# A change to a kernel

A Trainium2 kernel in raw Bass. Each change is traced through the code before it is run; then its result is given, and at the end why.

## The inputs

From the reference program:

~~~python
kernel_name = 'mk_xattn_ffn_d1_seqx_r2_35db0b'
~~~

The reference program's inputs, by name, type and shape:

~~~text
x: float32 [8, 1024, 512]
ctx_1024: float32 [8, 64, 512]
L0_xattn_ln_l_w: float32 [512]
L0_xattn_ln_l_b: float32 [512]
L0_xattn_ln_c_w: float32 [512]
L0_xattn_ln_c_b: float32 [512]
L0_xattn_Wq: float32 [512, 1024]
L0_xattn_Wkv: float32 [512, 2048]
L0_xattn_Wo: float32 [1024, 512]
L0_xattn_bo: float32 [512]
L0_ffn_clip_x: float32 [1]
L0_ffn_clip_down: float32 [1]
L0_ffn_w_gate: float32 [1408, 512]
L0_ffn_w_up: float32 [1408, 512]
L0_ffn_w_down: float32 [512, 1408]
~~~

## The kernel

This version passes the check below. Parts that the changes do not touch are left out, as marked.

~~~python
import numpy as np
import concourse.bass as bass
import concourse.mybir as mybir
from contextlib import ExitStack
fp32 = mybir.dt.float32
fp16 = mybir.dt.float16
bf16 = mybir.dt.bfloat16
i32 = mybir.dt.int32
ALU = mybir.AluOpType
ACT = mybir.ActivationFunctionType
AX = mybir.AxisListType
P = 128
NB, NTOK, D = 8, 1024, 512
SEQ, H, DH = 64, 16, 64
INNER = H * DH
FF = 1408
GT = 512
NG = NB * NTOK // GT
TT = GT // P
DC = D // P
IC = INNER // P
KT = 8
KS = SEQ // KT
FT = FF // P
NCTX = NB * SEQ
EPS = 1e-5
CLIP = 11.0
# ... lines 28 to 40 left out
UNITS = FT + DC
# ... lines 42 to 68 left out
def attention(nc, ctx, sem, keep, vectors, ctx_in, wq, wkv, wo, x_in, w_gate, w_up, w_down, kv_d, fold_d, x1_d, gate_up_q, down_q):
    sb = lambda n, s, d: ctx.enter_context(nc.sbuf_tensor(n, s, d))
    M = sb("M", [P, 2, DC, KT, P], fp16)
    kvb = sb("kvb", [P, 2, 2, IC, SEQ], fp16)
    cT = sb("cT", [P, 2, DC, NCTX], fp16)
    y = sb("y", [P, 2, D], fp32)
    y16 = sb("y16", [P, 2, 2, D], fp16)
    yT = sb("yT", [P, 2, 2, DC, GT], fp16)
    x = sb("x", [P, 4, TT, D], fp32)
    E = sb("E", [P, 2, KT, GT], fp32)
    p16 = sb("p16", [P, PSLOTS, 2, GT], fp16)
    VW = sb("VW", [P, 2, KT, D], fp16)
    esum = sb("esum", [P, GT], fp32)
    rtok = sb("rtok", [P, TT, H], fp32)
    rexp = sb("rexp", [P, TT, H, KS], fp32)
    stage = E[:, 1].rearrange("p t n -> p (t n)").bitcast(fp16).rearrange("p (k a q n) -> p k a q n", k=4, a=2, q=2)
# ... lines 85 to 92 left out
    inv = sb("ffn_row_inv", [P, 2], fp32)
    magic = keep.magic
    cx, cf = E[:, 0, 0:TT], E[:, 0, TT:KT]
# ... lines 96 to 107 stand in the diff
    vec_rows = raw[0:4 * DC, 4 * P:5 * P]
    q_parts_flat = raw[:, 5 * P:6 * P].bitcast(fp16).rearrange("p (a n) -> p a n", a=2)
    bias_rows_sb, bias_sel = rexp[0:H].rearrange("p t h s -> p (t h s)"), p16[:, :, :, :].rearrange("p k a n -> p (k a n)")[:, 2 * DC * INNER:].bitcast(fp32)[:, 0:NCTX]
# ... lines 111 to 117 left out
    SL, SB, SC, WK, WQ, WV, WO = 0, 1, 2, 4, 5, 6, 7
    sc = sb("operand_scales", [P, 2, 8], fp32)
    ccol = sb("context_cols", [P, 2, DC], fp32)
# ... lines 121 to 126 stand in the diff
    po = [ctx.enter_context(nc.psum_tensor(f"po{i}", [P, 512], fp32)) for i in range(2)]
    pd = ctx.enter_context(nc.psum_tensor("pd", [P, 512], fp32))
    x_loaded = [sem(f"x_loaded{i}") for i in range(4)]
    x1_stored = [sem(f"x1_stored{i}") for i in range(4)]
    keys_loaded, values_loaded, kv_stored = sem("keys_loaded"), sem("values_loaded"), sem("kv_stored")
    made, ld_vec, ld_c, ld_w, ld_misc = sem("const_made"), sem("ld_vec"), sem("ld_c"), [[sem(f"ld_w{k}_{c}") for c in range(DC)] for k in range(4)], sem("ld_misc")
    const_turned, step, sig = sem("const_turned"), sem("open_step"), sem("clip_exp")
    c_centred, c_turned, c_hi, c_full, c_lo = sem("c_centred"), sem("c_turned"), sem("c_hi"), sem("c_full"), sem("c_lo")
    w_hi, w_lo = [sem("wk_hi"), sem("wv_hi")], [sem("wk_lo"), sem("wv_lo")]
# ... lines 136 to 139 left out
    spread_in, spread_out, scales = sem("spread_in"), sem("spread_out"), sem("scales")
    qb_ready, qb_split = sem("qb_ready"), sem("qb_split")
    bias_rows, rows_out, bias_all, biases = sem("bias_rows"), sem("rows_out"), sem("bias_all"), sem("biases")
# ... lines 143 to 153 left out
    magic_set, f_loaded, f_step, f_known = sem("magic_set"), sem("f_loaded"), sem("f_step"), sem("f_known")
    f_scaled, f_rounded, f_spilled = sem("f_scaled"), sem("f_rounded"), sem("f_spilled")
    keep.done = dict(scores=scores, m_psum=m_psum, v_psum=v_psum, f_spilled=f_spilled, x1_stored=x1_stored, x1_seen=x1_seen)
    xg = x_in.rearrange("b (j t p) d -> (b j) p t d", j=2, p=P)
    M2 = M[:, :, :, :, :].rearrange("p a c t (w u) -> p a c t w u", w=2)
    fold_units = fold_d.rearrange("a q r t n -> a (q r t) n").rearrange("a (h k p) n -> a k p h n", h=2, p=P)
    last_p16 = yT[:, :, :, :, :].rearrange("p j a c n -> p (j a c n)").rearrange("p (t a n) -> p t a n", t=KT, a=2)
    unit_tiles = lambda u: (2 * u, 2 * u + 1) if u < FT else ()
    unit_size = lambda u: 2 * D if u < FT else FF
    fold_operand = lambda b, kind: kv16[kind][:, 0] if b == 0 else kvb[:, kind]
    scaled_before = lambda u: 2 * min(u, FT) + max(u - FT, 0)
    def probs(g, a, t):
        return last_p16[:, t, a] if g == NG - 1 else p16[:, (KT * g + t) % PSLOTS, a]
# ... lines 167 to 169 left out
        if v > 0:
            eng.wait_ge(s, v)
    def keys_folded_in(s):
# ... lines 173 to 179 stand in the diff
        return po[n % 2][:].rearrange("p (b s) -> p b s", b=NB)
    def on_sync(sp):
        def load_keys(b):
# ... lines 183 to 187 left out
        def store_kv(kind):
            sp.wait_ge(kv_hi[kind], IC)
            sp.wait_ge(kv_lo[kind], IC)
            sp.dma_start(kv_d[:, :, kind].rearrange("b p n -> p b n"),
                         kv16[kind].rearrange("p b a c s -> p b (a c s)")).then_inc(kv_stored, 16)
            sp.wait_ge(kv_stored, 16 * kind + 16)
        def load_opening():
# ... lines 195 to 199 left out
            for c in range(DC):
                sp.dma_start(wq32[:, c], wq_of[:, c]).then_inc(ld_w[1][c], 16)
            for c in range(DC):
                sp.dma_start(wk32[:, c], wkv_of[0][:, c]).then_inc(ld_w[0][c], 16)
# ... lines 204 to 206 left out
            sp.dma_start(keep.bo[:], bo.rearrange("(a n) -> a n", a=1).broadcast_to((P, D))).then_inc(ld_misc, 16)
            sp.dma_start(keep.clips[:, 0:1], clip_x.rearrange("(a n) -> a n", a=1).broadcast_to((P, 1))).then_inc(ld_misc, 16)
            sp.dma_start(keep.clips[:, 1:2], clip_down.rearrange("(a n) -> a n", a=1).broadcast_to((P, 1))).then_inc(ld_misc, 16)
            for c in range(DC):
                sp.dma_start(wv32[:, c], wkv_of[1][:, c]).then_inc(ld_w[2][c], 16)
# ... lines 212 to 214 left out
        def turn(g, t):
            sp.wait_ge(y_lo, 4 * g + t + 1)
            if t == 0:
                wait(sp, scores, 8 * (g - 1))
            sp.dma_start_transpose(yT[:, g % 2, :, :, t * P:(t + 1) * P].rearrange("p a c n -> p (a c) n"),
                                   y16[:, t % 2].rearrange("p a n -> p (a n)")).then_inc(y_turned[t % 2], 16)
# ... lines 221 to 231 left out
            for a in range(2):
                sp.dma_start(VW[:, a], fold_d[a].rearrange("q r t n -> (q r) t n")).then_inc(fold_loaded, 16)
        def load_unit(u):
# ... lines 235 to 241 stand in the diff
                    sp.dma_start(raw[:, k * D:(k + 1) * D], src).then_inc(f_loaded, 16)
            else:
                sp.dma_start(raw[:], w_down.rearrange("(c p) i -> c p i", p=P)[u - FT]).then_inc(f_loaded, 16)
# ... lines 245 to 249 left out
            else:
                sp.dma_start(down_q.rearrange("(c p) i -> c p i", p=P)[u - FT], quant[:]).then_inc(f_spilled, 16)
        def store_x1(g):
# ... lines 253 to 262 stand in the diff
            load_x(g)
        load_keys(1)
        store_kv(1)
        for s in range(STEPS):
            if 1 < s <= UNITS + 1:
                spill_unit(s - 2)
            if 1 <= s <= UNITS:
                load_unit(s - 1)
            if s + 1 < NG:
                turn(s + 1, 0)
                turn(s + 1, 1)
            if 4 <= s + 2 < NG:
                load_x(s + 2)
            if s + 1 < NG:
                turn(s + 1, 2)
                turn(s + 1, 3)
# ... lines 279 to 285 left out
            if bv is not None and bv + 1 < NB:
                load_values(bv + 1)
            if bv is not None and 1 <= bv and bv + 1 < NB:
# ... lines 289 to 291 left out
    def on_gpsimd(pool):
        do = Counter(pool, made)
        do(nc.gpsimd.memset(keep.ident32[:], 0.0))
        do(nc.gpsimd.affine_select(out=keep.ident32[:], in_=keep.ident32[:], compare_op=ALU.not_equal, fill=1.0,
                                   base=0, pattern=[[-1, P]], channel_multiplier=1))
        do(nc.gpsimd.memset(keep.head_rows[:], 1.0))
        do(nc.gpsimd.affine_select(out=keep.head_rows[:], in_=keep.head_rows[:], compare_op=ALU.is_ge, fill=0.0,
                                   base=0, pattern=[[1, P]], channel_multiplier=-KS))
        do(nc.gpsimd.affine_select(out=keep.head_rows[:], in_=keep.head_rows[:], compare_op=ALU.is_ge, fill=0.0,
                                   base=KS - 1, pattern=[[-1, P]], channel_multiplier=KS))
        nc.gpsimd.memset(magic[:, 0:1], MAGIC).then_inc(magic_set, 1)
        nc.gpsimd.memset(magic[:, 1:2], -MAGIC).then_inc(magic_set, 1)
# ... lines 304 to 308 left out
        def bias(g, t):
            pool.wait_ge(ln_y, 4 * g + t + 1)
            nc.gpsimd.tensor_tensor(x[:, g % 4, t], x[:, g % 4, t], keep.bo[:], ALU.add).then_inc(x_biased, 1)
        def add_up(g, t):
            pool.wait_ge(exps, 8 * g + t + 1)
            if t == 1:
                wait(pool, dens, g)
                nc.gpsimd.tensor_tensor(esum[:], E[:, g % 2, 0], E[:, g % 2, 1], ALU.add).then_inc(sums, 1)
# ... lines 317 to 323 stand in the diff
                                      cT[:, a, c].rearrange("p (b t s) -> p b s t", b=NB, s=KS)).then_inc(c_ordered, 1)
        pool.wait_ge(ld_misc, 48)
        for t in range(TT):
            bias(0, t)
        for s in range(NG):
            more = s + 1 < NG
            for t in range(1, KT):
# ... lines 331 to 333 left out
            if 1 <= s <= UNITS:
                round_unit(s - 1)
    def on_scalar(act):
        def high_y(g, t):
            act.wait_ge(ln_y, 4 * g + t + 1)
            wait(act, y_turned[t % 2], 32 * g + 16 * (t // 2))
            nc.scalar.activation(y16[:, t % 2, 0], y[:, t % 2], ACT.Copy).then_inc(y_hi, 1)
        def fold_key(b, u):
            act.wait_ge(m_psum, 8 * b + u + 1)
            nc.scalar.activation(M2[:, 0, u // 2, :, u % 2, :], ring[u % 4][:].rearrange("p (t u) -> p t u", t=KT),
                                 ACT.Copy, scale=mcol[:, u // 2:u // 2 + 1]).then_inc(m_hi, 1)
# ... lines 345 to 349 left out
        def fold(s, u):
            if keys_folded_in(s) is not None:
                fold_key(keys_folded_in(s), u)
            elif values_folded_in(s) is not None:
                fold_value(values_folded_in(s), u)
        def cap(g, t):
            act.wait_ge(scores, 8 * g + t + 1)
            if g % 2 == 1:
                act.wait_ge(fold_spilled[t // 2], 32 * ((g - 1) // 2) + 32)
# ... lines 359 to 366 stand in the diff
            act.wait_ge(capped, 8 * g + t + 1)
            nc.scalar.activation(E[:, g % 2, t], E[:, g % 2, t], ACT.Relu, scale=-1.0, bias=keep.bounds[:, 0:1]).then_inc(floored, 1)
        def exp(g, t):
            act.wait_ge(floored, 8 * g + t + 1)
            nc.scalar.activation(E[:, g % 2, t], E[:, g % 2, t], ACT.Exp, bias=keep.bounds[:, 1:2]).then_inc(exps, 1)
# ... lines 372 to 378 stand in the diff
            else:
                wait(act, outs, 4 * (g - 1) if t < PSLOTS - KT else 4 * g)
            nc.scalar.activation(probs(g, 0, t), E[:, g % 2, t], ACT.Copy).then_inc(prob_hi, 1)
# ... lines 382 to 386 left out
        def scale_unit(u):
            act.wait_ge(f_known, u + 1)
            for k in range(2) if u < FT else range(1):
                part = slice(k * D, (k + 1) * D) if u < FT else slice(0, FF)
                nc.scalar.activation(raw[:, part], raw[:, part], ACT.Identity, scale=inv[:, k:k + 1], bias=magic[:, 0:1]).then_inc(f_scaled, 1)
        def weight_high(kind, chunks):
            for c in chunks:
# ... lines 394 to 400 stand in the diff
            act.wait_ge(kv_ready[kind], n + 1)
            nc.scalar.activation(half_of(kind, 0, n), pair_product(n), ACT.Copy).then_inc(kv_hi[kind], 1)
        def q_high(n):
            if n == 0:
                act.wait_ge(scales, 3)
            act.wait_ge(q_turned, n + 1)
            nc.scalar.activation(keep.wqT16[:, 0, n, :], ring[n % 4][:], ACT.Copy, scale=sc[:, 0, WQ:WQ + 1]).then_inc(q_hi, 1)
        def wo_high():
# ... lines 409 to 414 stand in the diff
            nc.scalar.activation(cT[:, 0, c, :], ring[c][:], ACT.Identity, scale=ccol[:, 0, c:c + 1], bias=ccol[:, 1, c:c + 1]).then_inc(c_hi, 1)
            nc.scalar.activation(cf[:, c], ring[c][:], ACT.Identity, scale=ccol[:, 0, c:c + 1], bias=ccol[:, 1, c:c + 1]).then_inc(c_full, 1)
# ... lines 417 to 423 stand in the diff
        q_high(1)
# ... lines 425 to 446 stand in the diff
                exp(s, t)
# ... lines 448 to 460 stand in the diff
    def on_vector(dve):
        def norm_stats(g):
# ... lines 463 to 471 left out
        def norm_rstd(g):
            base = LN_STEPS * g + 2 * TT
            dve.wait_ge(ln_step, base)
            nc.vector.tensor_scalar(rv[:], mv[:, :, 1], 1.0 + EPS, EPS * EPS, ALU.mult, ALU.add).then_inc(ln_step, 1)
# ... lines 476 to 479 left out
        def norm_rows(g, t):
            wait(dve, y_lo, 4 * g + t - 1)
            nc.vector.tensor_scalar(y[:, t % 2], x[:, g % 4, t], mv[:, t, 0:1], rs[:, t:t + 1], ALU.subtract, ALU.mult).then_inc(ln_y, 1)
        def low_y(g, t):
            dve.wait_ge(y_hi, 4 * g + t + 1)
            nc.vector.tensor_tensor(y16[:, t % 2, 1], y[:, t % 2], y16[:, t % 2, 0], ALU.subtract).then_inc(y_lo, 1)
        def fold_key(b, u):
            dve.wait_ge(m_hi, 8 * b + u + 1)
            nc.vector.scalar_tensor_tensor(M2[:, 1, u // 2, :, u % 2, :], ring[u % 4][:].rearrange("p (t u) -> p t u", t=KT),
                                           mcol[:, u // 2:u // 2 + 1], M2[:, 0, u // 2, :, u % 2, :], ALU.mult, ALU.subtract).then_inc(m_lo, 1)
# ... lines 490 to 498 left out
        def invert(g):
            dve.wait_ge(dens, g + 1)
            nc.vector.reciprocal(rtok[:].rearrange("p t h -> p (t h)"), pd[:, 0:TT * H]).then_inc(rdens, 1)
            dve.wait_ge(rdens, 2 * g + 1)
            nc.vector.tensor_copy(rexp[:], rtok[:].rearrange("p t (h a) -> p t h a", a=1).broadcast_to((P, TT, H, KS))).then_inc(rdens, 1)
        def divide(g, t):
            if t == 0:
                dve.wait_ge(rden_turned, g + 1)
            dve.wait_ge(exps, 8 * g + t + 1)
            nc.vector.tensor_tensor(E[:, g % 2, t], E[:, g % 2, t], pd[:], ALU.mult).then_inc(prob, 1)
        def low(g, t):
            dve.wait_ge(prob_hi, 8 * g + t + 1)
            nc.vector.tensor_tensor(probs(g, 1, t), E[:, g % 2, t], probs(g, 0, t), ALU.subtract).then_inc(prob_lo, 1)
        def take(g, t):
# ... lines 513 to 516 left out
            nc.vector.tensor_tensor_reduce(xt, po[t % 2][:], xt, keep.out_scale[:], -3e38,
                                           ALU.add, ALU.max, row[:, 2:3]).then_inc(outs_taken, 1)
# ... lines 519 to 525 left out
        def unit_range(u):
            dve.wait_ge(f_loaded, 16 * (2 * min(u + 1, FT) + max(u + 1 - FT, 0)))
            if u < FT:
                scale = keep.row_scale[:, :, :].rearrange("p w t -> p (w t)")[:, 2 * u:2 * u + 2]
                src = raw[:, 0:2 * D].rearrange("p (t d) -> p t d", t=2)
            else:
                scale, src = keep.down_scale[:, u - FT:u - FT + 1], raw[:]
            n = 2 if u < FT else 1
            nc.vector.tensor_reduce(scale, src, AX.X, ALU.max, apply_absolute_value=True).then_inc(f_step, 1)
            dve.wait_ge(f_step, 2 * u + 1)
            nc.vector.tensor_scalar(scale, scale, 1.0 / QMAX, None, ALU.mult).then_inc(f_step, 1)
            dve.wait_ge(f_step, 2 * u + 2)
            wait(dve, f_scaled, scaled_before(u))
            nc.vector.reciprocal(inv[:, 0:n], scale).then_inc(f_known, 1)
# ... lines 540 to 543 left out
        do = Counter(dve, step)
        spreads = [0]
        def spread(k0, k1):
            for k in range(k1 - k0):
                ins = nc.vector.tensor_scalar(diag[:, k], keep.ident32[:], amax[:, k0 + k:k0 + k + 1], None, ALU.mult)
            ins.then_inc(spread_in, 1)
        def largest(k0, k1):
            n = k1 - k0
            spreads[0] += 1
            dve.wait_ge(spread_out, spreads[0])
            do(nc.vector.tensor_reduce(reach[:, k0:k1], misc[:, 0:n * P].rearrange("p (k n) -> p k n", k=n), AX.X, ALU.max))
# ... lines 555 to 561 left out
        def weight_scale(k, w32, loaded):
            for c in range(DC):
                if k != WO or c == 0:
                    dve.wait_ge(loaded[c], 16)
                nc.vector.tensor_reduce(wmax[:, k - WK, c:c + 1], w32[:, c], AX.X, ALU.max, apply_absolute_value=True).then_inc(step, 1)
# ... lines 567 to 575 stand in the diff
            k = (WK, WV)[kind]
            dve.wait_ge(w_hi[kind], c + 1)
            nc.vector.scalar_tensor_tensor(w16[kind][:, 1, c], (wk32, wv32)[kind][:, c], sc[:, 0, k:k + 1], w16[kind][:, 0, c],
                                           ALU.mult, ALU.subtract).then_inc(w_lo[kind], 1)
        def kv_low(kind, n):
            dve.wait_ge(kv_hi[kind], n + 1)
            nc.vector.tensor_tensor(half_of(kind, 1, n), pair_product(n), half_of(kind, 0, n), ALU.subtract).then_inc(kv_lo[kind], 1)
        def q_low(n):
            dve.wait_ge(q_hi, n + 1)
            nc.vector.scalar_tensor_tensor(keep.wqT16[:, 1, n, :], ring[n % 4][:], sc[:, 0, WQ:WQ + 1], keep.wqT16[:, 0, n, :],
                                           ALU.mult, ALU.subtract).then_inc(q_lo, 1)
        def wo_low(k):
            dve.wait_ge(o_hi, k + 1)
            nc.vector.scalar_tensor_tensor(keep.wo16[:, 1, 2 * k:2 * k + 2], wo32[:, 2 * k:2 * k + 2], sc[:, 0, WO:WO + 1],
                                           keep.wo16[:, 0, 2 * k:2 * k + 2], ALU.mult, ALU.subtract).then_inc(o_lo, 1)
        def vectors_known():
            do(nc.vector.memset(ones[:], 1.0))
            do(nc.vector.memset(q_parts_flat, 0.0))
            do(nc.vector.memset(keep.bounds[:, 0:1], 2 * CLIP))
            do(nc.vector.memset(keep.bounds[:, 1:2], -CLIP))
            dve.wait_ge(made, 2)
            do(nc.vector.tensor_reduce(keep.own_row[:], keep.ident32[:].rearrange("p (h s) -> p s h", s=KS), AX.X, ALU.add))
            dve.wait_ge(const_turned, 2)
            do(nc.vector.tensor_scalar(keep.head_cols[:], misc[:, 4 * DC:4 * DC + H], 1.0 / PROB_GAIN, None, ALU.mult))
            do(nc.vector.tensor_copy(cols[:].rearrange("p k c -> p (k c)"), misc[:, 0:4 * DC]))
            do(nc.vector.tensor_reduce(amax[:, 0:4], cols[:], AX.X, ALU.max, apply_absolute_value=True))
            spread(0, 4)
            largest(0, 4)
            do(nc.vector.tensor_tensor(reach[:, SC:SC + 1], reach[:, SC:SC + 1], reach[:, SC + 1:SC + 2], ALU.add))
# ... lines 605 to 607 left out
            nc.vector.tensor_scalar(ccol[:].rearrange("p k c -> p (k c)"), cols[:, 2:4, :].rearrange("p k c -> p (k c)"), sc[:, 0, SC:SC + 1],
                                    CTX_GAIN, ALU.mult, ALU.mult).then_inc(scales, 1)
        def context_norm():
# ... lines 611 to 615 left out
            do(nc.vector.tensor_scalar(cr[:, 2], cmv[:, :, 1], EPS, None, ALU.add))
# ... lines 617 to 620 left out
        def split_q_bias():
            dve.wait_ge(qb_ready, 1)
            do(nc.vector.tensor_scalar(tmp[:, 0:1], sc[:, 0, WQ:WQ + 1], sc[:, 0, SB:SB + 1], Q_BIAS_GAIN, ALU.mult, ALU.mult))
            do(nc.vector.tensor_scalar(qb[:], pd[:, 0:IC], tmp[:, 0:1], None, ALU.mult))
            rows = (slice(0, 64), slice(64, 128))
            at = (slice(0, IC * H, H + 1), slice(IC, IC * H, H + 1))
            for h in range(2):
                do(nc.vector.tensor_copy(q_parts_flat[rows[h], 0, at[h]], qb[rows[h], :]))
                nc.vector.tensor_tensor(q_parts_flat[rows[h], 1, at[h]], qb[rows[h], :], q_parts_flat[rows[h], 0, at[h]],
                                        ALU.subtract).then_inc(qb_split, 1)
        def score_scales():
            do(nc.vector.tensor_tensor(tmp[:, 1:2], sc[:, 1, WQ:WQ + 1], sc[:, 1, SC:SC + 1], ALU.mult))
            do(nc.vector.tensor_tensor(tmp[:, 1:2], tmp[:, 1:2], sc[:, 1, WK:WK + 1], ALU.mult))
            do(nc.vector.tensor_scalar(keep.score_scale[:], tmp[:, 1:2], sc[:, 1, SL:SL + 1],
# ... lines 635 to 653 stand in the diff
                                       ALU.mult, ALU.mult))
            nc.vector.reciprocal(keep.out_unscale[:], keep.out_scale[:]).then_inc(out_known, 1)
            dve.wait_ge(sig, 1)
            do(nc.vector.tensor_scalar(keep.clips[:], keep.clips[:], 1.0, None, ALU.add))
            do(nc.vector.reciprocal(keep.clips[:], keep.clips[:]))
            do(nc.vector.tensor_scalar(keep.clips[:], keep.clips[:], 1.0 / QMAX, None, ALU.mult))
# ... lines 660 to 665 stand in the diff
            dve.wait_ge(c_full, c + 1)
            nc.vector.tensor_tensor(cT[:, 1, c, :], cf[:, c], cT[:, 0, c, :], ALU.subtract).then_inc(c_lo, 1)
# ... lines 668 to 720 stand in the diff
        for s in range(NG):
# ... lines 722 to 749 stand in the diff
            if more:
                if s > 0:
                    take(s - 1, 1)
                for u in FOLD_AFTER[1]:
                    fold(s, u)
                if ahead:
                    norm_rstd(s + 2)
                if s > 0:
# ... lines 758 to 768 stand in the diff
        divide(last, 1)
        low(last, 0)
        take(last - 1, 2)
        for t in range(2, KT):
            divide(last, t)
            low(last, t - 1)
            if t == 5:
                take(last - 1, 3)
        low(last, KT - 1)
# ... lines 778 to 783 left out
    def on_tensor(pe):
        def ring_free(s, t):
            if s == 0:
                pe.wait_ge(m_lo, 4 + t + 1)
            elif keys_folded_in(s - 1) is not None:
                pe.wait_ge(m_lo, 8 * keys_folded_in(s - 1) + 4 + t + 1)
            elif values_folded_in(s - 1) is not None:
# ... lines 791 to 806 left out
        def denominators(g):
            pe.wait_ge(sums, 7 * g + 7)
            wait(pe, prob, 8 * g)
            for t in range(TT):
                ins = nc.tensor.matmul(pd[:, t * H:(t + 1) * H], esum[:, t * P:(t + 1) * P], keep.head_cols[:], start=True, stop=True)
            ins.then_inc(dens, 1)
        def turn_back(g):
            pe.wait_ge(rdens, 2 * g + 2)
            for t in range(TT):
                ins = nc.tensor.transpose(pd[:, t * P:(t + 1) * P], rexp[:, t].rearrange("p h s -> p (h s)"), keep.ident32[:])
            ins.then_inc(rden_turned, 1)
        def fold_keys(b, c):
            u = 2 * c
            kb = fold_operand(b, 0)
            if c == 0 and b > 0:
                pe.wait_ge(keys_loaded, 16 * b)
            if c >= 2:
                pe.wait_ge(m_lo, 8 * b + u - 2)
            elif b == 0:
                pe.wait_ge(kv_lo[0], IC)
                pe.wait_ge(q_lo, IC)
            else:
                pe.wait_ge(capped, 8 * (2 * b - 1) + 4 + u + 2)
            w = slice(c * P, (c + 1) * P)
            for q in range(IC):
                for n, (i, j) in enumerate(SPLITS):
                    for h in range(2):
                        at = slice(64 * h, 64 * h + 64)
                        out = ring[(u + h) % 4][:].rearrange("p (t q s) -> p t q s", t=KT, q=IC)[:, :, q, :]
                        ins = nc.tensor.matmul(out, keep.wqT16[at, i, q, w],
                                               kb[at, j, q, :].rearrange("p (t s) -> p t s", t=KT),
                                               start=(n == 0), stop=(n == 2), tile_position=(64 * h, 0))
                        if q == IC - 1 and n == 2:
                            ins.then_inc(m_psum, 1)
        def fold_values(b, k):
# ... lines 842 to 845 left out
            if k == 0 and b == 0:
                pe.wait_ge(kv_lo[1], IC)
# ... lines 848 to 852 left out
            for n, (i, j) in enumerate(SPLITS):
                for h in range(2):
                    at = slice(64 * h, 64 * h + 64)
# ... lines 856 to 868 left out
        def output(g, t, between):
            if t == 0:
                pe.wait_ge(fold_loaded, 32 * (g // 2 + 1))
            if g == 0 and t < 2:
                pe.wait_ge(kv_lo[1], IC)
            wait(pe, outs_taken, 4 * g + t - 1)
            w = slice(t * P, (t + 1) * P)
            for k in range(KT):
                if t == 0:
                    pe.wait_ge(prob_lo, 8 * g + k + 1)
                ins = split_products(nc, po[t % 2][:], probs(g, 0, k)[:, w], probs(g, 1, k)[:, w], VW[:, 0, k], VW[:, 1, k],
                                     k == 0, k == KT - 1)
                if k == 1 and t in (1, 2):
                    between(t - 1)
            ins.then_inc(outs, 1)
        spreads = [0]
        def spread(n):
            spreads[0] += 1
            pe.wait_ge(spread_in, spreads[0])
            for k in range(n):
                ins = nc.tensor.matmul(misc[:, k * P:(k + 1) * P], ones[:], diag[:, k], start=True, stop=True)
            ins.then_inc(spread_out, 1)
        def product(kind, n):
            if n >= 2:
                pe.wait_ge(kv_lo[kind], n - 1)
            elif kind == 1:
                pe.wait_ge(kv_lo[0], IC - 1 + n)
            if n == 0 and kind == 1:
                pe.wait_ge(c_ordered, 2 * DC)
            w = slice(n * P, (n + 1) * P)
            for c in range(DC):
                if n == 0:
                    pe.wait_ge(c_lo, c + 1)
                    pe.wait_ge(w_hi[kind], c + 1)
                    pe.wait_ge(w_lo[kind], c + 1)
                ins = split_products(nc, po[n % 2][:], w16[kind][:, 0, c, w], w16[kind][:, 1, c, w], (cT, cTv)[kind][:, 0, c, :], (cT, cTv)[kind][:, 1, c, :],
                                     c == 0, c == DC - 1)
            ins.then_inc(kv_ready[kind], 1)
        def project_bias(n):
            for c in range(DC):
# ... lines 909 to 925 stand in the diff
            else:
                pe.wait_ge(q_lo, n - 3)
# ... lines 928 to 931 left out
        nc.tensor.transpose(misc[:, 4 * DC:4 * DC + H], keep.head_rows[:], keep.ident32[0:H, 0:H]).then_inc(const_turned, 1)
        pe.wait_ge(ld_vec, 64)
        nc.tensor.transpose(misc[:, 0:4 * DC], vec_rows, keep.ident32[0:4 * DC, 0:4 * DC]).then_inc(const_turned, 1)
# ... lines 935 to 984 stand in the diff
                else:
                    turn_back(s)
# ... lines 987 to 994 stand in the diff
            output(NG - 1, t, lambda k: None)
    return on_sync, on_gpsimd, on_scalar, on_vector, on_tensor
def ffn(nc, ctx, sem, keep, gate_up_q, down_q, x1_d, h_d, out):
    sb = lambda n, s, d: ctx.enter_context(nc.sbuf_tensor(n, s, d))
# ... lines 999 to 1011 left out
    magic = keep.magic
# ... lines 1013 to 1032 left out
    scales_ready, magic_set, ones_set = sem("scales_ready"), sem("warm"), sem("ones_set")
# ... lines 1034 to 1050 left out
    def fetch(sp):
        sp.wait_ge(done["f_spilled"], 16 * FT)
        sp.wait_ge(done["m_psum"], 8 * NB)
        sp.wait_ge(done["v_psum"], 8 * NB)
        for k in range(2):
            sp.dma_start_transpose((wg, wu)[k], gate_up_q[k * FF:(k + 1) * FF]).then_inc(w_turned[k], 16)
        sp.wait_ge(done["scores"], KT * NG)
        for g in range(2):
            sp.dma_start(xa[g], x1_d[g]).then_inc(a_loaded[g], 16)
    do = [0]
# ... lines 1061 to 1073 left out
        do[0] = c.n
# ... lines 1075 to 1078 left out
    keep.fetch, keep.range_of_rows, keep.centre = fetch, range_of_rows, centre
    def on_sync(sp):
# ... lines 1081 to 1083 left out
        def turn_weights(k):
            sp.wait_ge(done["f_spilled"], 16 * UNITS)
            sp.dma_start_transpose(wd, down_q).then_inc(w_turned[2], 16)
        def turn(g):
            sp.wait_ge(x_rounded, g)
            wait(sp, ups, FT * (g - 1))
            for t in range(TT):
                sp.dma_start_transpose(xqT[:, g % 2, :, t * P:(t + 1) * P], xq[:, t]).then_inc(x_turned[g % 2], 16)
# ... lines 1092 to 1124 left out
    def on_gpsimd(pool):
        nc.gpsimd.memset(one[:, 9:10], 0.0).then_inc(magic_set, 1)
        pool.wait_ge(magic_set, 1)
        nc.gpsimd.partition_all_reduce(one[:, 10:11], one[:, 9:10], P, bass.bass_isa.ReduceOp.max).then_inc(magic_set, 1)
# ... lines 1129 to 1133 left out
        for q in range(NG):
            slot = (2 + q) % 4
            pool.wait_ge(r_loaded[slot], 16 * (q // 4) + 16)
            for t in range(TT):
                pool.wait_ge(down_taken, 4 * q + t + 1)
                nc.gpsimd.tensor_tensor(xa[slot][:, t], xa[slot][:, t], sg[:, t], ALU.add).then_inc(added, 1)
    def on_scalar(act):
# ... lines 1141 to 1144 left out
        act.wait_ge(magic_set, 1)
        nc.scalar.activation(one[:, 11:12], one[:, 9:10], ACT.Silu)
        for t in range(TT):
            act.wait_ge(x_turned0, t + 1)
            nc.scalar.activation(xqT[:, 0, :, t * P:(t + 1) * P], pu[t][:].rearrange("p (c n) -> p c n", c=DC),
                                 ACT.Identity, bias=magic[:, 1:2]).then_inc(x_kept0, 1)
# ... lines 1151 to 1154 left out
        for q in range(NG):
# ... lines 1156 to 1158 left out
            for m in range(FT):
                nc.scalar.activation(hb[:, slot, m], hb[:, slot, m], ACT.Identity, scale=hscale[:, m:m + 1], bias=magic[:, 0:1]).then_inc(h_scaled, 1)
    def on_vector(dve):
# ... lines 1162 to 1165 left out
        nc.vector.tensor_reduce(one[:, 0:1], far[:], AX.X, ALU.max).then_inc(range_in, 1)
# ... lines 1167 to 1170 left out
        for t in range(TT):
            nc.vector.tensor_scalar(xa[0][:, t], xa[0][:, t], rowq[:, t:t + 1], QMAX, ALU.mult, ALU.min).then_inc(x_step, 1)
            dve.wait_ge(x_step, TT + 2 * t + 1)
            nc.vector.tensor_scalar(xa[0][:, t], xa[0][:, t], -QMAX - 1.0, MAGIC, ALU.max, ALU.add).then_inc(x_step, 1)
# ... lines 1175 to 1178 left out
        def round_x(g, part):
# ... lines 1180 to 1188 left out
            if part == 2:
# ... lines 1190 to 1192 left out
                nc.vector.tensor_scalar(xq[:], xa[j], MAGIC, MAGIC, ALU.add, ALU.subtract).then_inc(x_rounded, 1)
# ... lines 1194 to 1198 left out
        def reach(g, i):
            dve.wait_ge(hs, FT * g + i + 1)
            nc.vector.tensor_reduce(hmax_g[:, i:i + 1], hb[:, HOME[g], i], AX.X, ALU.max, apply_absolute_value=True).then_inc(reaches, 1)
# ... lines 1202 to 1219 left out
        nc.vector.tensor_reduce(one[:, 1:2], hmax[:], AX.X, ALU.max).then_inc(range_in, 1)
# ... lines 1221 to 1244 left out
    def on_tensor(pe):
        def up(g, i):
            n = FT * g + i
            at = slice(i * P, (i + 1) * P)
# ... lines 1249 to 1291 left out
def program(nc, x, ctx_in, ln_l_w, ln_l_b, ln_c_w, ln_c_b, wq, wkv, wo, bo, clip_x, clip_down, w_gate, w_up, w_down, out):
    with ExitStack() as ctx:
        sb = lambda n, s, d: ctx.enter_context(nc.sbuf_tensor(n, s, d))
        keep = Kept()
        keep.ident32 = sb("ident32", [P, P], fp32)
        keep.head_cols = sb("head_cols", [P, H], fp32)
        keep.head_rows = sb("head_rows", [H, P], fp32)
        keep.own_row = sb("own_row", [P, KS], fp32)
        keep.bo = sb("bo", [P, D], fp32)
        keep.clips = sb("clips", [P, 2], fp32)
        keep.row_scale = sb("row_scale", [P, 2, FT], fp32)
        keep.score_bias = sb("score_bias", [P, NCTX // KS], fp32)
        keep.score_scale = sb("score_scale", [P, 1], fp32)
        keep.bounds = sb("score_bounds", [P, 2], fp32)
        keep.out_scale = sb("out_scale", [P, 1], fp32)
        keep.out_unscale = sb("out_unscale", [P, 1], fp32)
        keep.rows = sb("x1_rows", [P, NG * TT, 4], fp32)
        keep.down_scale = sb("down_scale", [P, DC], fp32)
        keep.magic = sb("magic", [P, 2], fp32)
        keep.rowq = sb("rowq", [P, NG * TT], fp32)
        keep.rtmp = sb("rtmp", [P, NG * TT], fp32)
        keep.rvar = sb("rvar", [P, NG * TT], fp32)
        keep.far = sb("far", [P, NG * TT], fp32)
        keep.one = sb("one", [P, 12], fp32)
        keep.w = sb("w", [P, 3, FT * D], bf16)
        halves = keep.w[:, :, :].rearrange("p k n -> p (k n)").bitcast(fp16)
        keep.wqT16 = halves[:, 0:2 * IC * D].rearrange("p (a c n) -> p a c n", a=2, c=IC)
        keep.wo16 = halves[:, 2 * IC * D:4 * IC * D].rearrange("p (a c n) -> p a c n", a=2, c=IC)
# ... lines 1320 to 1325 left out
        with ExitStack() as signals:
            sem = lambda n: signals.enter_context(nc.semaphore(n))
# ... lines 1328 to 1374 left out
~~~

## The check

Each version is built for the chip and then run in the instruction-level simulator with its race detector on. The run must end, and the outputs must be finite and agree with the reference within bounds. A version can fail by a data race, a semaphore race, a deadlock, NaN or inf, wrong values, a read of memory that it has not written, or a refusal by the build. The simulator fills memory that was never written with NaN and refuses most reads of bytes that still belong to an earlier tile. The race detector takes semaphore waits and drains, with what follows from them, as order. Queue order serves between TensorE's matmuls and transposes, except in the row-tile case below; on another engine it does not order a compute instruction's write after an earlier compute instruction's read, whatever the distance. It also counts as data races, when nothing orders them, two engines on one PSUM bank and 32-partition quadrant, reads included; two matmuls from different row tiles of one tiling mode into one bank and quadrant; and two Pool instructions in which different Q7 cores both read or both write the same 16 partitions, the cores being counted from each operand's start partition. A wait on an engine's compute instruction covers its earlier compute instructions. Most reads of SBUF or PSUM bytes last written under another tensor's name are refused, padding included.

## Change 1, to the kernel above

~~~diff
--- before.py
+++ after.py
@@ -96,12 +96,12 @@
     wide = lambda half: half.rearrange("p (c n) -> p c n", c=DC)
     wk32 = wide(M[:, :, :, :, :].rearrange("p a c t u -> p (a c t u)").bitcast(fp32))
     wq32 = wide(x[:, 2:4].rearrange("p g t d -> p (g t d)"))
-    wv32, wo32 = wide(E[:, 1].rearrange("p t n -> p (t n)")), E[:, 0]
+    wv32, wo32 = wide(E[:, 1].rearrange("p t n -> p (t n)")), E[:, 1]
     halves16 = lambda flat: flat.rearrange("p (a c n) -> p a c n", a=2, c=DC)
     parts16 = lambda flat: flat.rearrange("p (b a c s) -> p b a c s", b=NB, a=2, c=IC)
     vw_flat = VW[:, :, :, :].rearrange("p a t n -> p (a t n)")
     p_flat = p16[:, :, :, :].rearrange("p k a n -> p (k a n)")[:, 0:2 * DC * INNER]
-    w16 = [halves16(vw_flat), halves16(M[:, :, :, :, :].rearrange("p a c t u -> p (a c t u)"))]
+    w16 = [halves16(vw_flat), halves16(E[:, 0].rearrange("p t n -> p (t n)").bitcast(fp16))]
     cTv = yT[:, 1]
     kv16 = [parts16(p_flat), parts16(vw_flat)]
     diag = raw[:, 0:4 * P].rearrange("p (k n) -> p k n", k=4)
@@ -121,6 +121,7 @@
     mcol = sb("key_cols", [P, DC], fp32)
     qb = sb("q_bias", [P, IC], fp32)
     tmp = sb("scale_tmp", [P, 4], fp32)
+    warm = sb("table_warm", [P, 1], fp32)
     wmax = sb("weight_max", [P, 4, DC], fp32)
     misc = ctx.enter_context(nc.psum_tensor("misc", [P, 512], fp32))
     ring = [ctx.enter_context(nc.psum_tensor(f"ring{i}", [P, 512], fp32)) for i in range(4)]
@@ -173,7 +174,11 @@
         return (s - 1) // 2 + 1 if s >= 1 and s % 2 == 1 and s + 1 < NG else None
     def values_folded_in(s):
         return s // 2 if s % 2 == 0 and s < NG else None
-    FOLD_AFTER = ((0, 1, 2, 3), (), (4, 5, 6, 7), ())
+    def highs_beside(s, t):
+        if s == 1:
+            return ((), (), (), (0, 1), (2,), (3, 4), (5,), (6, 7))[t]
+        return (t + 2,) if s > 1 and t < 6 else ()
+    FOLD_AFTER = ((0, 1, 2, 3), (4, 5, 6, 7), (), ())
     def half_of(kind, a, n):
         return kv16[kind][:, :, a, n, :]
     def pair_product(n):
@@ -235,7 +240,7 @@
             wait(sp, f_rounded, u)
             if u == 0:
                 sp.wait_ge(out_known, 1)
-                sp.wait_ge(biases, 2)
+                sp.wait_ge(biases, 1)
             if u < FT:
                 for k, n in enumerate(unit_tiles(u)):
                     src = (w_gate, w_up)[n // FT].rearrange("(t p) d -> t p d", p=P)[n % FT]
@@ -253,10 +258,12 @@
             sp.wait_ge(x1_seen, g + 1)
             sp.dma_start(x1_d[g], x[:, g % 4]).then_inc(x1_stored[g % 4], 16)
         load_opening()
-        sp.wait_ge(c_lo, DC)
+        turn(0, 0)
+        turn(0, 1)
+        sp.wait_ge(w_lo[1], DC)
         sp.dma_start(wo32, wo.rearrange("(c p) n -> p c n", p=P)).then_inc(ld_w[3][0], 16)
-        for t in range(TT):
-            turn(0, t)
+        turn(0, 2)
+        turn(0, 3)
         store_kv(0)
         sp.wait_ge(q_lo, IC)
         for g in range(2, 4):
@@ -317,7 +324,7 @@
             else:
                 pool.wait_ge(sums, 7 * g + t - 1)
                 nc.gpsimd.tensor_tensor(esum[:], esum[:], E[:, g % 2, t], ALU.add).then_inc(sums, 1)
-        pool.wait_ge(c_lo, DC)
+        pool.wait_ge(w_lo[0], DC)
         for a in range(2):
             for c in range(DC):
                 nc.gpsimd.tensor_copy(cTv[:, a, c].rearrange("p (b s t) -> p b s t", b=NB, s=KS),
@@ -359,8 +366,8 @@
             else:
                 wait(act, prob_lo, 8 * (g - 2) + t + 1)
             k = 8 * (g // 2) + t
-            if t == 0 and g in (0, 2):
-                act.wait_ge(biases, g // 2 + 1)
+            if t == 0 and g == 0:
+                act.wait_ge(biases, 1)
             nc.scalar.activation(E[:, g % 2, t], ring[t % 4][:], ACT.Relu, scale=keep.score_scale[:],
                                  bias=keep.score_bias[:, k:k + 1]).then_inc(capped, 1)
         def floor(g, t):
@@ -372,7 +379,7 @@
         def high(g, t):
             act.wait_ge(prob, 8 * g + t + 1)
             if g == 0 and t == 0:
-                act.wait_ge(bias_rows, 2)
+                act.wait_ge(bias_rows, 1)
                 act.wait_ge(kv_stored, 16)
             if g == NG - 1:
                 act.wait_ge(scores, KT * NG)
@@ -394,7 +401,7 @@
                 if c == 0:
                     act.wait_ge(scales, (2, 4)[kind])
                 if c == 0 and kind == 1:
-                    act.wait_ge(w_lo[0], DC)
+                    act.wait_ge(c_lo, DC)
                 nc.scalar.activation(w16[kind][:, 0, c], (wk32, wv32)[kind][:, c], ACT.Copy,
                                      scale=sc[:, 0, (WK, WV)[kind]:(WK, WV)[kind] + 1]).then_inc(w_hi[kind], 1)
         def kv_high(kind, n):
@@ -409,6 +416,8 @@
             act.wait_ge(scales, 5)
             for k in range(DC):
                 nc.scalar.activation(keep.wo16[:, 0, 2 * k:2 * k + 2], wo32[:, 2 * k:2 * k + 2], ACT.Copy, scale=sc[:, 0, WO:WO + 1]).then_inc(o_hi, 1)
+        act.wait_ge(magic_set, 2)
+        nc.scalar.activation(warm[:], magic[:, 0:1], ACT.Identity)
         act.wait_ge(scales, 1)
         for c in range(DC):
             act.wait_ge(c_turned, c + 1)
@@ -417,7 +426,6 @@
         weight_high(0, range(DC))
         act.wait_ge(ld_misc, 48)
         nc.scalar.activation(keep.clips[:], keep.clips[:], ACT.Exp, scale=-1.0).then_inc(sig, 1)
-        act.wait_ge(magic_set, 2)
         kv_high(0, 0)
         kv_high(0, 1)
         q_high(0)
@@ -425,22 +433,23 @@
         for n in range(2, IC):
             kv_high(0, n)
             q_high(n)
-            if n >= 4:
-                weight_high(1, (n - 4,))
+            if 3 <= n < 7:
+                weight_high(1, (n - 3,))
+            if n in (3, 4, 6, 7):
+                high_y(0, {3: 0, 4: 1, 6: 2, 7: 3}[n])
         for n in range(IC):
             kv_high(1, n)
             if n < 4:
-                high_y(0, n)
-            if n == 3:
+                fold_key(0, 2 * n)
+                fold_key(0, 2 * n + 1)
+            if n == 5:
                 wo_high()
-        for u in range(8):
-            fold_key(0, u)
         for s in range(NG):
             more = s + 1 < NG
             for t in range(KT):
                 cap(s, t)
-                if s > 0 and t < 6:
-                    high(s - 1, t + 2)
+                for k in highs_beside(s, t):
+                    high(s - 1, k)
                 floor(s, t)
                 if more and t % 2 == 1:
                     high_y(s + 1, t // 2)
@@ -448,13 +457,13 @@
             for t in range(TT):
                 for u in FOLD_AFTER[t]:
                     fold(s, u)
-                if t == 0 and 1 <= s <= UNITS:
+                if t == 1 and 1 <= s <= UNITS:
                     scale_unit(s - 1)
                 if s == 0 and t == 1:
                     rescale(0)
                 if more and t == 1:
                     rescale(s + 1)
-                if t >= 2:
+                if t >= 2 and s > 0:
                     high(s, t - 2)
         for t in range(2, KT):
             high(NG - 1, t)
@@ -567,9 +576,9 @@
             do.n += DC
             dve.wait_ge(step, do.n)
             do(nc.vector.tensor_reduce(amax[:, k:k + 1], wmax[:, k - WK], AX.X, ALU.max))
-            spread(k, k + 1)
         def weight_known(k):
-            largest(k, k + 1)
+            if k in (WK, WO):
+                largest(k, k + 1)
             operand_scale(k, k + 1, KV_TOP if k in (WK, WV) else OPER_TOP).then_inc(scales, 1)
             dve.wait_ge(scales, {WK: 2, WQ: 3, WV: 4, WO: 5}[k])
         def weight_low(kind, c):
@@ -635,19 +644,12 @@
                                        -(DH ** -0.5) * 2.0 ** OPER_TOP / (LN_GAIN * CTX_GAIN * KEY_GAIN), ALU.mult, ALU.mult))
             do(nc.vector.tensor_scalar(tmp[:, 2:3], tmp[:, 1:2], sc[:, 1, SB:SB + 1], -(DH ** -0.5) / (Q_BIAS_GAIN * CTX_GAIN),
                                        ALU.mult, ALU.mult))
-        def bias_rows_out(k):
-            dve.wait_ge(bias_rows, k + 1)
-            at = slice(0, SEQ) if k == 0 else slice(SEQ, NCTX)
-            nc.vector.tensor_copy(bias_rows_sb[:, at], misc[0:H, at]).then_inc(rows_out, 1)
-        def score_biases(k):
-            dve.wait_ge(bias_all, k + 1)
-            b0, b1 = (0, 1) if k == 0 else (1, NB)
-            at, to = slice(SEQ * b0, SEQ * b1), slice(KT * b0, KT * b1)
-            do(nc.vector.tensor_tensor(bias_sel[:, at].rearrange("p (b t s) -> p b t s", t=KT, s=KS),
-                                       misc[:, at].rearrange("p (b t s) -> p b t s", t=KT, s=KS),
-                                       keep.own_row[:].rearrange("p (a c s) -> p a c s", a=1, c=1).broadcast_to((P, b1 - b0, KT, KS)), ALU.mult))
-            do(nc.vector.tensor_reduce(keep.score_bias[:, to], bias_sel[:, at].rearrange("p (n s) -> p n s", s=KS), AX.X, ALU.add))
-            nc.vector.tensor_scalar(keep.score_bias[:, to], keep.score_bias[:, to], tmp[:, 2:3], CLIP, ALU.mult, ALU.add).then_inc(biases, 1)
+        def score_biases():
+            dve.wait_ge(bias_all, 1)
+            do(nc.vector.tensor_tensor(bias_sel[:].rearrange("p (n s) -> p n s", s=KS), misc[:].rearrange("p (n s) -> p n s", s=KS),
+                                       keep.own_row[:].rearrange("p (a s) -> p a s", a=1).broadcast_to((P, NCTX // KS, KS)), ALU.mult))
+            do(nc.vector.tensor_reduce(keep.score_bias[:], bias_sel[:].rearrange("p (n s) -> p n s", s=KS), AX.X, ALU.add))
+            nc.vector.tensor_scalar(keep.score_bias[:], keep.score_bias[:], tmp[:, 2:3], CLIP, ALU.mult, ALU.add).then_inc(biases, 1)
         def output_scales():
             do(nc.vector.tensor_tensor(tmp[:, 3:4], sc[:, 1, WO:WO + 1], sc[:, 1, SC:SC + 1], ALU.mult))
             do(nc.vector.tensor_scalar(keep.out_scale[:], tmp[:, 3:4], sc[:, 1, WV:WV + 1], 1.0 / (PROB_GAIN * CTX_GAIN * VALUE_GAIN),
@@ -660,6 +662,7 @@
         vectors_known()
         context_norm()
         weight_scale(WK, wk32, ld_w[0])
+        spread(WK, WK + 1)
         norm_stats(0)
         weight_known(WK)
         for c in range(DC):
@@ -668,53 +671,55 @@
         for c in range(DC):
             weight_low(0, c)
         weight_scale(WQ, wq32, ld_w[1])
+        weight_scale(WV, wv32, ld_w[2])
+        spread(WQ, WV + 1)
         kv_low(0, 0)
+        largest(WQ, WV + 1)
+        weight_known(WQ)
+        weight_known(WV)
         kv_low(0, 1)
-        weight_known(WQ)
         q_low(0)
         q_low(1)
         kv_low(0, 2)
         q_low(2)
-        weight_scale(WV, wv32, ld_w[2])
-        kv_low(0, 3)
-        q_low(3)
-        weight_known(WV)
-        kv_low(0, 4)
-        q_low(4)
         norm_aggregates(0)
-        kv_low(0, 5)
-        q_low(5)
         norm_rstd(0)
-        for n in range(6, IC):
+        for n in range(3, IC):
             kv_low(0, n)
             q_low(n)
-        norm_rows(0, 0)
-        norm_rows(0, 1)
-        for c in range(DC):
-            weight_low(1, c)
-        kv_low(1, 0)
-        weight_scale(WO, wo32.rearrange("p (c k) n -> p c (k n)", c=DC), ld_w[3])
-        kv_low(1, 1)
-        kv_low(1, 2)
-        low_y(0, 0)
-        norm_rows(0, 2)
-        weight_known(WO)
-        for n in range(3, IC):
-            kv_low(1, n)
-            if n < 6:
-                low_y(0, n - 2)
             if n == 3:
+                norm_rows(0, 0)
+                norm_rows(0, 1)
+            if n == 4:
+                low_y(0, 0)
+            if n == 5:
+                low_y(0, 1)
+                norm_rows(0, 2)
+            if n == 6:
                 norm_rows(0, 3)
+                low_y(0, 2)
+            if n == 7:
+                low_y(0, 3)
             if n >= 4:
-                wo_low(n - 4)
+                weight_low(1, n - 4)
         split_q_bias()
         score_scales()
-        for u in range(8):
-            fold_key(0, u)
-            if u == 3:
-                bias_rows_out(0)
-            if u == 5:
-                score_biases(0)
+        for n in range(IC):
+            kv_low(1, n)
+            if n < 4:
+                fold_key(0, 2 * n)
+                fold_key(0, 2 * n + 1)
+            if n == 3:
+                weight_scale(WO, wo32.rearrange("p (c k) n -> p c (k n)", c=DC), ld_w[3])
+                spread(WO, WO + 1)
+            if n == 4:
+                weight_known(WO)
+            if n == 6:
+                dve.wait_ge(bias_rows, 1)
+                nc.vector.tensor_copy(bias_rows_sb, misc[0:H, :]).then_inc(rows_out, 1)
+        score_biases()
+        for k in range(DC):
+            wo_low(k)
         norm_stats(1)
         norm_aggregates(1)
         norm_rstd(1)
@@ -722,28 +727,29 @@
             more = s + 1 < NG
             ahead = s + 2 < NG
             for t in range(KT):
-                if s > 0 and t < 6:
-                    divide(s - 1, t + 2)
-                if s > 0 and t < 7:
-                    low(s - 1, t + 1)
+                for k in highs_beside(s, t):
+                    divide(s - 1, k)
+                    if k > 0:
+                        low(s - 1, k - 1)
+                if s > 0 and t == 6 + (s == 1):
+                    low(s - 1, KT - 1)
                 if more and t % 2 == 0:
                     norm_rows(s + 1, t // 2)
                 if more and t % 2 == 1:
                     low_y(s + 1, t // 2)
-                if s == 0 and t == 1:
-                    bias_rows_out(1)
-                if s == 0 and t == 3:
-                    score_biases(1)
+                if s == 1 and t == 1:
+                    invert(0)
             if s == 0:
                 output_scales()
-            if 1 <= s <= UNITS:
-                unit_range(s - 1)
             if s > 0:
                 take(s - 1, 0)
             if more:
                 for u in FOLD_AFTER[0]:
                     fold(s, u)
-            invert(s)
+            if s > 0:
+                invert(s)
+            if 1 <= s <= UNITS:
+                unit_range(s - 1)
             if ahead:
                 norm_stats(s + 2)
                 norm_aggregates(s + 2)
@@ -758,11 +764,11 @@
                     take(s - 1, 2)
                 for u in FOLD_AFTER[2]:
                     fold(s, u)
-                divide(s, 0)
                 if s > 0:
+                    divide(s, 0)
                     take(s - 1, 3)
-                divide(s, 1)
-                low(s, 0)
+                    divide(s, 1)
+                    low(s, 0)
         last = NG - 1
         take(last - 1, 1)
         divide(last, 0)
@@ -909,17 +915,17 @@
                 ins = nc.tensor.matmul(pd[:, n:n + 1], wq32[:, c, n * P:(n + 1) * P], cols[:, 1, c:c + 1], start=(c == 0), stop=(c == DC - 1))
             if n == IC - 1:
                 ins.then_inc(qb_ready, 1)
-        def bias_product(k):
-            b0, b1 = (0, 1) if k == 0 else (1, NB)
+        def bias_product():
+            pe.wait_ge(qb_split, 2)
+            pe.wait_ge(scales, 5)
             for n in range(IC):
                 for m, (i, j) in enumerate(SPLITS):
-                    ins = nc.tensor.matmul(misc[0:H, SEQ * b0:SEQ * b1], q_parts_flat[:, i, n * H:(n + 1) * H], kv16[0][:, b0:b1, j, n, :],
+                    ins = nc.tensor.matmul(misc[0:H, :], q_parts_flat[:, i, n * H:(n + 1) * H], kv16[0][:, :, j, n, :],
                                            start=(n == 0 and m == 0), stop=(n == IC - 1 and m == 2))
             ins.then_inc(bias_rows, 1)
-        def bias_expand(k):
-            pe.wait_ge(rows_out, k + 1)
-            at = slice(0, SEQ) if k == 0 else slice(SEQ, NCTX)
-            nc.tensor.matmul(misc[:, at], keep.head_rows[:], bias_rows_sb[:, at], start=True, stop=True).then_inc(bias_all, 1)
+        def bias_expand():
+            pe.wait_ge(rows_out, 1)
+            nc.tensor.matmul(misc[:], keep.head_rows[:], bias_rows_sb, start=True, stop=True).then_inc(bias_all, 1)
         def turn_q(n):
             if n < 4:
                 pe.wait_ge(c_full, n + 1)
@@ -935,50 +941,44 @@
         spread(4)
         for c in range(DC):
             pe.wait_ge(ld_w[1][c], 16)
-        for n in range(4):
-            project_bias(n)
+        project_bias(0)
+        project_bias(1)
         for t in range(TT):
             pe.wait_ge(c_centred, t + 1)
             for c in range(DC):
                 ins = nc.tensor.transpose(ring[c][:, t * P:(t + 1) * P], cx[:, t, c * P:(c + 1) * P], keep.ident32[:])
                 if t == TT - 1:
                     ins.then_inc(c_turned, 1)
-        project_bias(4)
+        project_bias(2)
         spread(1)
-        for n in range(5, IC):
+        for n in range(3, 7):
             project_bias(n)
         product(0, 0)
-        product(0, 1)
         turn_q(0)
         turn_q(1)
-        spread(1)
+        spread(2)
+        project_bias(7)
+        product(0, 1)
         for n in range(2, IC):
             product(0, n)
             turn_q(n)
+        for n in range(IC):
+            product(1, n)
+            if n < 4:
+                fold_keys(0, n)
             if n == 4:
                 spread(1)
-        for n in range(IC):
-            product(1, n)
-            if n == 2:
-                spread(1)
-        for c in range(2):
-            fold_keys(0, c)
-        pe.wait_ge(qb_split, 2)
-        bias_product(0)
-        for c in range(2, 3):
-            fold_keys(0, c)
-        bias_expand(0)
-        for c in range(3, DC):
-            fold_keys(0, c)
+            if n == 5:
+                bias_product()
+        bias_expand()
         for s in range(NG):
             more = s + 1 < NG
             for t in range(KT):
                 score(s, t)
-                if s == 0 and t == 1:
-                    pe.wait_ge(biases, 1)
-                    bias_product(1)
-                if s == 0 and t == 4:
-                    bias_expand(1)
+                if s == 1 and t == 0:
+                    denominators(0)
+                if s == 1 and t == 2:
+                    turn_back(0)
             def between(k):
                 if k == 0:
                     denominators(s)
@@ -987,8 +987,6 @@
             for t in range(TT):
                 if s > 0:
                     output(s - 1, t, between)
-                elif t in (1, 2):
-                    between(t - 1)
                 for u in FOLD_AFTER[t]:
                     fold(s, u)
         for t in range(TT):
~~~

### Trace

Step 1. Hunks in order.
- `wo32` moves from `E[:, 0]` to `E[:, 1]`; `w16[1]` moves from `M` to `E[:, 0]` as fp16.
- New SBUF tensor `warm`, [P, 1] fp32.
- `highs_beside` is new; `FOLD_AFTER` puts units 4..7 after t=1.
- `load_unit(0)` waits `biases` 1, was 2.
- Sync: `turn(0,0)`, `turn(0,1)`, wait `w_lo[1]` 4, load wo, `turn(0,2)`, `turn(0,3)`.
- Pool waits `w_lo[0]`, was `c_lo`.
- `cap` and `high`: `biases` 1, `bias_rows` 1. `weight_high(1)` waits `c_lo`.
- Scalar: warm-up read of `magic`; `weight_high(1)`, `high_y(0)`, `fold_key(0)`, `wo_high` are moved; highs of group 0 go into s=1; `scale_unit` goes to t=1.
- Vector: WQ and WV spread together; `norm_rows`, `weight_low(1)`, `fold_key(0)`, WO work, one `score_biases`, `wo_low`, `invert(0)`, group-0 divides and `unit_range` are moved.
- PE: matching moves of `spread`, `project_bias`, `fold_keys(0)`, a single `bias_product`/`bias_expand`, and `denominators(0)`/`turn_back(0)` in s=1.

Step 2. Space of `w16[1]`. `E[:, 0]` is 8·512 fp32 = 8192 fp16; needed 2·4·1024 = 8192. High chunk c lies on `E[:,0,c]` (cx), low chunk c on `E[:,0,4+c]` (cf). cx is last read by the PE transposes; Scalar waited `c_turned` for all c. cf is read by Vector up to `c_lo`; `act.wait_ge(c_lo, DC)` precedes the first high. Vector's own later write over cf needs more than queue order: it waits `w_hi[kind]`, and Scalar had waited `c_lo` 4 before that. Ordered.

Step 3. End of `w16[1]`: `cap(0, 0)` writes `E[:,0,0]` after `scores` 1, issued by PE after `product(1, 7)`. The wait covers those earlier PE reads.

Step 4. `wo32` over `wv32`. Readers of wv32 are `weight_scale(WV)`, `weight_high(1)` and `weight_low(1)`. `sp.wait_ge(w_lo[1], DC)` covers Vector, and through `w_hi` covers Scalar. Loading is waited by `dve.wait_ge(loaded[c], 16)` in `weight_scale(WO)`; Scalar gets it through `scales` 5.

Step 5. `stage` is also `E[:, 1]`. Could `fold_value` of s=0 overwrite wo32 before `wo_low`? Its body and PE's `o_lo` wait are left out. Scalar runs `high_y(1, 0)` in s=0 first, waiting `ln_y` 5; Vector issues that `norm_rows` after all four `wo_low`. That orders Scalar's writes, and Vector's own follow through `y_hi`.

Step 6. Spread counts. Vector: (0,4), WK, (5,7), WO give `spread_in` 1, 2, 3, 4. PE: `spread(4)`, `spread(1)`, `spread(2)`, `spread(1)`. WQ=5 and WV=6 are adjacent, so `largest(5, 7)` reads `misc[:, 0:256]`, just written. Each new diag write follows the previous `spread_out` wait. `scales` still rises 2, 3, 4, 5.

Step 7. Opening deadlock? Vector does `kv_low(0,0)`, then needs `spread_out` 3; PE does `product(0,0)`, two `turn_q`, `spread(2)`, and its `spread_in` 3 comes before `kv_low(0,0)`. Scalar's `kv_high(0,1)` needs `product(0,1)`, which waits on no `kv_lo`. It moves.

Step 8. n=3..7. Scalar `high_y(0,0)` at 3 meets `norm_rows(0,0)` at Vector's 3. At 4, `low_y(0,0)` and `weight_low(1,0)` find y_hi 1 and w_hi 1. At 6, `high_y(0,2)` wants `y_turned[0]` 16; sync issued `turn(0,0)` after y_lo 1, before its `w_lo[1]` wait. At 7, `weight_low(1,3)` finds w_hi 4 from Scalar's 6. `turn(0,2)` then follows. One y_turned DMA per semaphore is in flight, since y_lo 3 depends on the earlier full 16.

Step 9. Pool's changed wait: cT is written by Scalar and by Vector's `c_lo` instructions, which Vector issues before `weight_low(0, c)`. `w_lo[0]` 4 covers them, and c_full, which Scalar increments after c_hi for each c, was waited by Vector. `cTv` is rewritten by `turn(1, 0)` only after y_lo 5, when Vector has seen every `kv_hi[1]`, hence PE finished.

Step 10. Second product loop. `fold_keys(0,0)` uses ring 0, 1 after `q_lo` 8; c=1 uses 2, 3; c=2 wants m_lo 2, c=3 wants m_lo 4. Vector gives 2 at n=0 and 4 at n=1, both needing only products 0 and 1. `product(1,2)` wants kv_lo[1] 1. M no longer holds `w16[1]`; wk32's readers finished at `w_lo[0]`, which PE waited. Any hidden writer of `mcol` is not judged.

Step 11. WO: Vector's n=3 makes `spread_in` 4, PE spreads at n=4 and Vector's n=4 consumes it. Scalar's `wo_high` at n=5 and PE's `bias_product` at n=5 both wait `scales` 5, so the misc read by `largest` is over. Vector copies rows at n=6, after product 5; PE expands after `rows_out` 1.

Step 12. Shapes: `rexp[0:H]` is [16, 4·16·8 = 512]; the output is one 2 KiB bank. `misc` viewed as [P, 64, 8] times `own_row` broadcast to 64 gives `score_bias` [P, 64]. It is one PSUM input, legal for Vector. `bias_sel` lies past fp16 8192 of p16, beyond `kv16[0]`. The values equal the former two halves.

Step 13. The reduced waits: `q_parts_flat` and diag in `raw` are finished before `biases` 1, so `load_unit(0)` is safe. `high(0,0)` waits `bias_rows` 1, after all `fold_keys(0)` and `bias_product` reads of p16, plus `kv_stored` 16. wq32 is overwritten after `q_lo` 8, and `project_bias(7)` is issued before `turn_q(7)`.

Step 14. Group 0 in s=1. PE: score 0, `denominators(0)`, scores 1, 2, `turn_back(0)`. Vector at t=1: `low_y(2,0)` needs Scalar's `cap(1,1)`, hence score(1,1), issued earlier; then `invert(0)` gives rdens 2. pd was last read by `split_q_bias`, covered by `qb_split` 2. rexp's PE read was closed by `bias_all`. At t=3 `divide(0,0)` waits `rden_turned` 1, and score(1,3) follows without it. Pool's `add_up(1,1)` waits `dens` 1, already on its way.

Step 15. Counts for s=1: divides 0,1 | 2 | 3,4 | 5 | 6,7 and lows 0 | 1 | 2,3 | 4 | 5,6, then 7 at t=7. Eight each; Scalar's tuple is identical. For s>1, divides 2..7, lows 1..6, and low 7 at t=6, with divide 0, 1 and low 0 from the preceding pass. `denominators(1)` needs prob 8: reached.

Step 16. Rewriting rtok in `invert(1)` is a same-engine write after read: `rden_turned` 1 follows PE's `rdens` 2, so it is ordered. Middle trip: Vector does take 0, fold 0..3, `invert(s)`, `unit_range`; PE reaches `denominators(s)` inside output 1, whose sums come before Pool's `round_unit`. Scalar folds 4..7, then `scale_unit`. PE's `fold_keys` at c=2 waits m_lo 8b+2, already given. No cycle. Last trip: `invert(NG-1)` still runs as s>0. Sync's hidden fold lines are not judged.

Step 17. `warm` adds 4 bytes, written once and never read; `magic` is waited with `magic_set` 2.

Step 18. No printed line yields a fault. The riskiest new access is `w16[1]` over cx/cf, closed by `act.wait_ge(c_lo, DC)`; next is `wo32` under `stage`, closed by the `ln_y` wait of `high_y(1, 0)`. What is left out is PE's `fold`, the stage spill and the exact SBUF sum. The forecast is a pass.

Verdict before the run: it passes the check (chance of passing: 82 in 100).

### Result

The version passed the check. It also gave the right result on a Trainium2 chip.

## Why change 1 passed

A near version failed with a data race:

~~~text
PsumBankConflict: PSUM bank conflict (core 0): DVE READ(misc) and the earlier PE WRITE(misc) both use PSUM bank 0, partitions 0-31, and nothing orders them: the earlier instruction is PE instruction #457 and engine DVE is only synchronized with PE instructions through #438.
Prior Instruction I-8843 :  PE Matmult out=[dt.float32@misc_set:[[512, 16], [1, 512]]] in=[dt.float16@p16_set+128:[[10240, 128], [1024, 8], [1, 64]], dt.float16@ffn_raw_set+1312:[[2816, 128], [1, 16]]] start_tensor_calc=False stop_tensor_calc=False tile_size=(128, 32) tile_position=(0, 0) 
[cut]
~~~

From that version to this one:

~~~diff
--- before.py
+++ after.py
@@ -918,4 +918,5 @@
         def bias_product():
             pe.wait_ge(qb_split, 2)
+            pe.wait_ge(scales, 5)
             for n in range(IC):
                 for m, (i, j) in enumerate(SPLITS):
~~~

The place most easily broken is the bank `misc`. In tensor's second product loop, PE runs `spread(1)` at `n == 4` and `bias_product()` at `n == 5`. Vector reads that spread in `weight_known(WO)`, where `largest(k, k + 1)` reduces `misc[:, 0:n * P]`. The change moves `split_q_bias()` ahead of the WO work, so `qb_split` 2 no longer covers that read. `product(1, 5)` waits only `kv_lo[1]` 4, given by `kv_low(1, 3)`, also before it.

`pe.wait_ge(scales, 5)` closes the gap: `operand_scale` gives the fifth increment after `largest`. The near version lacks just this line. Its message names PE Matmult I-8843 writing `misc_set`, 16 partitions by 512 columns from fp16 operands, which is `bias_product`'s output, against a DVE READ of `misc` on bank 0, partitions 0-31. The DVE instruction is not named; it is likely the WO `largest`.

In the earlier passing kernel `split_q_bias()` stood after `weight_known(WO)`, so the `qb_split` wait covered it. The deciding rule, in the message and in the Trainium skill's PSUM page, is that two engines on one bank and quadrant need an order, reads included. The page adds that the chip raises `PSUM_COLLISION` and can return wrong data. The near version on a chip: not run.

The trace in hindsight. The forecast was right. Step 11 decided it: `bias_product` waits `scales` 5, "so the misc read by `largest` is over". That is the line whose removal fails, though step 18 ranked `w16[1]` over cx/cf and `wo32` under `stage` as riskier. The recounts hold: `spread_in` 1 to 4, `m_lo` 2 and 4, eight divides and eight lows for group 0 in s=1. Steps 5, 10 and 16 left the bodies of the value folds, the writer of `mcol` and the sync fold lines unjudged, and step 18 the SBUF sum; the pass settles those for the build and simulator, and the chip run gave the right result.

To carry over. When work that reads a shared PSUM bank is moved past the instruction whose semaphore the next writer waits on, recheck which increment now follows that read, and that the writer on the other engine waits for it before writing the same bank and quadrant.
